# A change to a kernel

A Trainium2 kernel in raw Bass. Each change is traced through the code before it is run; then its result is given, and at the end why.

## The inputs

The reference program's inputs, by name, type and shape:

~~~text
x: float32 [4, 256, 256]
ctx_512: float32 [4, 256, 64]
g_xattn: float32 [1]
g_ffn: float32 [1]
L0_xattn_W0: float32 [8, 64, 32]
L0_xattn_a_self0: float32 [8, 32]
L0_xattn_a_neigh0: float32 [8, 32]
L0_xattn_b0: float32 [8, 32]
L0_xattn_W1: float32 [8, 256, 32]
L0_xattn_a_self1: float32 [8, 32]
L0_xattn_a_neigh1: float32 [8, 32]
L0_xattn_b1: float32 [8, 32]
L0_ffn_w_router: float32 [8, 256]
L0_ffn_wg: float32 [8, 640, 256]
L0_ffn_wu: float32 [8, 640, 256]
L0_ffn_wd: float32 [8, 256, 640]
L0_ffn_sg: float32 [2, 640, 256]
L0_ffn_su: float32 [2, 640, 256]
L0_ffn_sd: float32 [2, 256, 640]
~~~

## The kernel

This version passes the check below. Parts that the changes do not touch are left out, as marked.

~~~python
# ... lines 1 to 3 stand in the diff
F32 = mybir.dt.float32
BF16 = mybir.dt.bfloat16
U32 = mybir.dt.uint32
I32 = mybir.dt.int32
ALU = mybir.AluOpType
ACT = mybir.ActivationFunctionType
AX = mybir.AxisListType
P = 128
B, N, D = 4, 256, 256
F_IN = 64
HEADS, FO = 8, 32
E, NSH, I = 8, 2, 640
T = B * N
HV = N // P
TT = T // P
KC = D // P
IC = I // P
TOPK = 2
SLOT_TILES = TOPK * TT + E - 1
REGION = T + P
REGIONS = E + 1
ROW = D + 8
W_COL, ID_COL = D, D + 1
QUAD = 4
UNITS = HV * HEADS // QUAD
# ... lines 29 to 33 left out
GU = 2 * I
W_EXP = KC * GU + IC * D
GATE_CHUNKS = ((0, 256), (256, 256), (512, 128))
# ... lines 37 to 43 stand in the diff
PEELED = 4
ROUTED_LOOPS = (SLOT_TILES - 1 - PEELED) // SLOTS_IN
N_PARAMS = 2 * LAYERS * D + 2
QUADS = HEADS // QUAD
ORDER = ((0, 0), (1, 0), (2, 0), (0, 1), (3, 0), (1, 1), (2, 1), (3, 1))
STREAM = len(ORDER)
ALL_UNITS = STREAM * UNITS
LAST = STREAM - 1
PAIR = 2
# ... lines 53 to 67 left out
def filler_slots(w):
    if w < FIRST_FILL:
        return ()
    if w < SECOND_FILL:
        first = 2 * (w - FIRST_FILL) - 1
        return tuple((0, s) if 0 <= s < PIECES + len(DOWNS) else None for s in (first, first + 1))
# ... lines 74 to 79 stand in the diff
def build(nc, x, ctx_t, w0, w1, params, bias_t, w_router, w_experts, slots, out):
    with ExitStack() as stack:
        def sb(name, shape, dt=F32):
            return stack.enter_context(nc.sbuf_tensor(name, shape, dt))[(slice(None),) * len(shape)]
        def bank(name, shape, dt=F32):
            return stack.enter_context(nc.psum_tensor(name, shape, dt))[(slice(None),) * len(shape)]
# ... lines 86 to 92 stand in the diff
        router_w = sb("router_w", [P, KC, E])
        tanh_gates = sb("tanh_gates", [P, 2])
        hidden = sb("hidden", [P, NSH * IC * N])
        hid_shared = hidden.rearrange("p (e i n) -> p e i n", e=NSH, i=IC)
        hid = hidden[:, 0:2 * I].rearrange("p (s i) -> p s i", s=2)
        hid_t = hidden[:, 2 * I:4 * I].rearrange("p (s i n) -> p s i n", s=2, i=IC)
        gate_tanh = sb("gate_tanh", [P, 3, N])
        gate_silu = sb("gate_silu", [P, 3, N])
        y_sb = sb("y_sb", [P, HV, D])
        tile_in = sb("tile_in", [P, SLOTS_IN, ROW])
# ... lines 103 to 107 left out
        def carve(shape, dt=F32):
            n = 1
            for s in shape[1:]:
                n *= s
            n = n if dt == F32 else (n + 1) // 2
            a = scratch_at[0]
            scratch_at[0] = a + n
            assert scratch_at[0] <= E * W_EXP
            v = weights[:, a:a + n]
            if dt != F32:
                v = v.bitcast(dt)
            if len(shape) == 3:
                v = v.rearrange("p (a b) -> p a b", a=shape[1])
            return v
        x_in = [carve([P, HV, D]) if n < PAIR else sb(f"x_in{n}", [P, HV, D]) for n in range(B)]
# ... lines 123 to 133 left out
        rest = carve([P, N])
        logits = carve([P, AHEAD, QUAD * N])
        probs_t = carve([P, 2, QUAD * HV * P])
        neg_max = carve([P, AHEAD, QUAD])
        sums = carve([P, PAIR, HV * HEADS])
        o_inv = carve([P, HV * HEADS])
        invb = carve([P, QUADS, N])
        bias = carve([P, 3, LAYERS * QUADS])
        stats = [carve([P, HV, 8]) for c in range(PAIR)]
        att = carve([P, QUADS, N])
        inv_wide = att.rearrange("p a (h f) -> p (a h) f", f=FO)
# ... lines 145 to 150 stand in the diff
        def bias_col(kind, layer, quad):
            a = layer * QUADS + quad
            return bias[:, kind, a:a + 1]
        ps_z = bank("ps_z", [P, 2, 512])
        ps_pt = bank("ps_pt", [P, QUAD * HV * P])
        ps_y = ps_pt.rearrange("p (h c d) -> p h c d", h=HV, c=PAIR)
        ps_f = bank("ps_f", [P, 512])
        ps_t = bank("ps_t", [P, 512])
        ps_o = bank("ps_o", [P, 512])
        ps_gu = bank("ps_gu", [P, 512])
        ps_chunk = (ps_gu, ps_z[:, 0, :], ps_z[:, 1, :])
        ld_w0, ld_w1, ld_router = sem("ld_w0"), sem("ld_w1"), sem("ld_router")
        ld_params0, ld_params = sem("ld_params0"), sem("ld_params")
        ld_x = [sem(f"ld_x{n}") for n in range(B)]
        ld_ctx = [sem(f"ld_ctx{c}") for c in range(PAIR)]
        ld_shared = sem("ld_shared")
        ld_expert = [sem(f"ld_expert{e}") for e in range(E)]
        const_step, ident_ready = sem("const_step"), sem("ident_ready")
        pick8_ready, pick_ready, ramp_ready = sem("pick8_ready"), sem("pick_ready"), sem("ramp_ready")
        gates_ready, prod_ready, wa_step, wa_ready = sem("gates_ready"), sem("prod_ready"), sem("wa_step"), sem("wa_ready")
        dstep, bn_ready, var_ready, inv_ready, mask_ready = sem("dstep"), sem("bn_ready"), sem("var_ready"), sem("inv_ready"), sem("mask_ready")
        mask_step = sem("mask_step")
        pool_passed = sem("pool_passed")
        node_scores, feat_ready, feat_copied, parts_ready = sem("node_scores"), sem("feat_ready"), sem("feat_copied"), sem("parts_ready")
        z_ready, z_copied, bent_ready, max_ready = sem("z_ready"), sem("z_copied"), sem("bent_ready"), sem("max_ready")
        probs_ready, probs_turned = sem("probs_ready"), sem("probs_turned")
        probs_copied = sem("probs_copied")
        o_ready, o_read, exp_ready = sem("o_ready"), sem("o_read"), sem("exp_ready")
        sums_inverted, invb_turned, invb_copied = sem("sums_inverted"), sem("invb_turned"), sem("invb_copied")
        h0_ready, h1_ready, h1_turned, h1_read = sem("h0_ready"), sem("h1_ready"), sem("h1_turned"), sem("h1_read")
        ld_bias, bias_ready = sem("ld_bias"), sem("bias_ready")
        x_norm_ready, x_norm_turned, x_norm_copied = sem("x_norm_ready"), sem("x_norm_turned"), sem("x_norm_copied")
        rows_copied, router_ready, router_exped = sem("rows_copied"), sem("router_ready"), sem("router_exped")
        both_ready, ranks_ready, ranks_read = sem("both_ready"), sem("ranks_ready"), sem("ranks_read")
        sent_ready, st_rows = sem("sent_ready"), sem("st_rows")
        gu_ready, tanh_ready, silu_ready, hid_ready = sem("gu_ready"), sem("tanh_ready"), sem("silu_ready"), sem("hid_ready")
        y_ready, y_saved, st_base = sem("y_ready"), sem("y_saved"), sem("st_base")
        fill_step, st_fill, table_ready = sem("fill_step"), sem("st_fill"), sem("table_ready")
        r_gu, r_tanh, r_silu, r_hid = sem("r_gu"), sem("r_tanh"), sem("r_silu"), sem("r_hid")
        r_ht, r_htc, r_y, r_ysb = sem("r_ht"), sem("r_htc"), sem("r_y"), sem("r_ysb")
        r_ld = [sem(f"r_ld{i}") for i in range(SLOTS_IN)]
        r_xt, r_xtc, r_add = sem("r_xt"), sem("r_xtc"), sem("r_add")
        w_exp = weights.rearrange("p (e w) -> p e w", e=E + NSH)
        router_exp = sb("router_exp", [P, HV, E])
        score_r = sb("score_r", [P, HV, E])
        sel = sb("sel", [P, TOPK, HV * E])
        both_bf = sb("both_bf", [P, HV * E], BF16)
        tmp_r = sb("tmp_r", [P, HV * E])
        best = sb("best", [P, TOPK, HV])
        top_r = sb("top_r", [P, HV])
        before = sb("before", [P, HV * E])
        next_row = sb("next_row", [P, E])
        pos_f = sb("pos_f", [P, TOPK, HV])
        pos = sb("pos", [P, PAIR, TOPK, HV], U32)
        token_id = sb("token_id", [P, HV])
        fill_r = sb("fill_r", [P, E])
        tiles_r = sb("tiles_r", [P, 3, E])
        cmp_r = sb("cmp_r", [P, SLOT_TILES * E])
        start_r = sb("start_r", [P, SLOT_TILES])
        expert_f = sb("expert_f", [P, SLOT_TILES])
        expert_i = sb("expert_i", [P, SLOT_TILES], I32)
        row_i = sb("row_i", [P, SLOT_TILES], I32)
        ramp_pri = sb("ramp_pri", [P, E])
        ramp_region = sb("ramp_region", [P, E])
        ramp_128 = sb("ramp_128", [P, TT])
        ramp_tile = sb("ramp_tile", [P, SLOT_TILES])
# ... lines 217 to 224 left out
        def _(sp):
            def load_ctx(n):
                sp.dma_start(ctx_sb[n % PAIR][0:F_IN, :], ctx_t[n]).then_inc(ld_ctx[n % PAIR], 16)
            def load_x(n):
                sp.dma_start(x_in[n], x[n * N:(n + 1) * N, :].rearrange("(h p) d -> p h d", p=P)).then_inc(ld_x[n], 16)
# ... lines 230 to 237 left out
            sp.dma_start(w1_sb, w1.rearrange("(k p) n -> p k n", p=P)).then_inc(ld_w1, 16)
            sp.dma_start(bias[:, 0, :], bias_t).then_inc(ld_bias, 16)
            sp.dma_start(router_w, w_router.rearrange("(k p) e -> p k e", p=P)).then_inc(ld_router, 16)
            for n in range(PAIR, B):
                load_x(n)
            for n in range(PAIR, B):
                sp.wait_ge(feat_ready, n - PAIR + 1)
                load_ctx(n)
            sp.dma_start(w_exp[:, E:E + NSH, :], w_experts[E:E + NSH].rearrange("e p w -> p e w")).then_inc(ld_shared, 16)
            sp.wait_ge(fill_step, 3)
            fill = pad_row.rearrange("p (o r) -> p o r", o=1).to_broadcast([P, REGION // P, ROW])
            for e in range(REGIONS):
                sp.dma_start(slots[e * REGION:(e + 1) * REGION, :].rearrange("(k p) r -> p k r", p=P), fill).then_inc(st_fill, 16)
            sp.dma_start(out[T:T + P, :], zero_row).then_inc(st_fill, 16)
            for e in range(E - LATE):
# ... lines 253 to 258 stand in the diff
            sp.wait_ge(table_ready, 1)
            def load_tile(j, slot):
                row = sp.value_load(row_i[0:1, bass.ds(j, 1)], min_val=0, max_val=REGION * REGIONS - P)
                sp.dma_start(tile_in[:, slot, :], slots[bass.ds(row, P), :]).then_inc(r_ld[slot], 16)
            for j in range(SLOTS_IN):
                load_tile(j, j)
            FULL = SLOT_TILES // SLOTS_IN - 1
            with sp.Fori(1, 1 + FULL) as q:
                for s in range(SLOTS_IN):
                    j = SLOTS_IN * q + s
                    sp.wait_ge(r_add, 16 * (j - SLOTS_IN + 1))
                    load_tile(j, s)
            for j in range(SLOTS_IN * (1 + FULL), SLOT_TILES):
                sp.wait_ge(r_add, 16 * (j - SLOTS_IN + 1))
                load_tile(j, j % SLOTS_IN)
            sp.wait_ge(r_add, 16 * SLOT_TILES)
        @block.gpsimd
        def _(pool):
# ... lines 277 to 291 left out
            pool.memset(ones_bf, 1.0).then_inc(ramp_ready, 1)
            pool.memset(below, 1.0).then_inc(const_step, 1)
            pool.wait_ge(const_step, 5)
            pool.affine_select(out=below, in_=below, compare_op=ALU.is_gt, fill=0.0, base=0,
                               pattern=[[1, P]], channel_multiplier=-1).then_inc(ramp_ready, 1)
            for ramp, step, first, mult in ((ramp_pri, -1, E, 0), (ramp_128, P, 0, 0), (ramp_tile, 1, 0, 0),
                                            (ramp_region, REGION, 0, 0), (next_row, REGION, 0, 0), (token_id, P, 0, 1)):
                pool.iota(ramp, pattern=[[step, ramp.shape[1]]], base=first, channel_multiplier=mult,
                          allow_small_or_imprecise_dtypes=True).then_inc(ramp_ready, 1)
            pool.memset(zero_row, 0.0).then_inc(fill_step, 1)
            pool.memset(pad_row, 0.0).then_inc(fill_step, 1)
# ... lines 303 to 319 stand in the diff
                for k in range(TOPK):
# ... lines 321 to 327 stand in the diff
                    pool.tensor_scalar(mask[n][:, half, :], x_in[n][:, half, :], stats[c][:, half, 6:7], stats[c][:, half, 7:8],
                                       ALU.subtract, ALU.mult).then_inc(mask_step, 1)
                pool.wait_ge(mask_step, HV * (n + 1))
                pool.tensor_scalar(mask[n], mask[n], 1.0, MASK, ALU.subtract, ALU.mult).then_inc(mask_ready, 1)
            for n in range(B):
# ... lines 333 to 339 left out
                                           w1_sb[:, k, :].rearrange("p (s h f) -> p s h f", s=1, h=HEADS).to_broadcast([P, SIDES, HEADS, FO]),
                                           a_of[:, 1], ALU.mult).then_inc(prod_ready, 1)
            for n in range(B):
                if n == 2:
                    pool.wait_ge(st_fill, 16 * (REGIONS + 1))
                    send_rows(0, 0)
# ... lines 346 to 352 stand in the diff
            def add_tile(j, slot, y_slot):
                pool.wait_ge(r_ysb, j + 1)
                pool.sem_inc(pool_passed, 1)
                pool.indirect_dma_start(
                    out=out, out_offset=bass.IndirectOffsetOnAxis(ap=tile_in[:, slot, ID_COL:ID_COL + 1].bitcast(U32), axis=0),
                    in_=y_sb[:, y_slot, :], in_offset=None, compute_op=ALU.add).then_inc(r_add, 16)
                pool.wait_ge(r_add, 16 * (j + 1))
            with pool.Fori(0, SLOT_TILES // SLOTS_IN) as q:
                for s in range(SLOTS_IN):
                    add_tile(SLOTS_IN * q + s, s, s % 2)
            for j in range(SLOT_TILES - SLOT_TILES % SLOTS_IN, SLOT_TILES):
                add_tile(j, j % SLOTS_IN, j % 2)
        @block.tensor
        def _(pe):
# ... lines 367 to 402 left out
            def scores(w):
                L, u = w // UNITS, w % UNITS
                half, quad = u // 2, u % 2
                v = parts_t[L % PAIR]
                if u == 0:
                    pe.wait_ge(parts_ready, L + 1)
                if w > 0:
                    pe.wait_ge(z_copied, w)
                for pair in range(QUAD // 2):
                    h = quad * QUAD + 2 * pair
                    pe.matmul(ps_z[:, pair, :], v[0:PART_ROWS, half * P:(half + 1) * P],
                              pick_self[0:PART_ROWS, h:h + 2, :], start=True, stop=False, skip_group_check=True)
                    for i in range(2):
                        mm = pe.matmul(ps_z[:, pair, i * N:(i + 1) * N], pick_neigh[0:PART_ROWS, h + i, :],
                                       v[0:PART_ROWS, :], start=False, stop=True, skip_group_check=True)
                mm.then_inc(z_ready, 1)
# ... lines 419 to 425 left out
            def weigh(w):
                L, u = w // UNITS, w % UNITS
                half, quad = u // 2, u % 2
# ... lines 429 to 442 left out
            def turn_rows(src, done):
                for half in range(HV):
                    for k in range(KC):
                        mm = pe.transpose(ps_t[:, (k * HV + half) * P:(k * HV + half + 1) * P],
                                          src[:, half, k * P:(k + 1) * P], ident)
                mm.then_inc(done, 1)
            def spread_inverse(L):
# ... lines 450 to 453 left out
                for quad in range(QUADS):
                    for half in range(HV):
                        a = half * HEADS + quad * QUAD
                        v = inv_wide[:, a:a + QUAD, :].rearrange("p h f -> p (h f)")
                        mm = pe.transpose(ps_f[:, quad * N + half * P:quad * N + (half + 1) * P], v, ident)
                mm.then_inc(invb_turned, 1)
            def turn_h1(L):
                n = ORDER[L][0]
                pe.wait_ge(h1_ready, n + 1)
                for half in range(HV):
                    for quad in range(QUADS):
                        mm = pe.transpose(ps_t[:, half * D + quad * P:half * D + (quad + 1) * P],
                                          elu[L % PAIR][:, quad, half * P:(half + 1) * P], ident)
# ... lines 467 to 473 stand in the diff
                    for k in range(KC):
                        mm = pe.matmul(dst[:, half * E:(half + 1) * E], x_norm_t[n % PAIR][:, k, half * P:(half + 1) * P],
                                       router_w[:, k, :], start=(k == 0), stop=(k == KC - 1))
                mm.then_inc(router_ready, 1)
            def ranks(n, dst):
                pe.wait_ge(both_ready, n + 1)
                first, second = both_bf[:, 0:E], both_bf[:, E:2 * E]
                pe.matmul(dst[:, 0:E], below, first, start=True, stop=True)
                pe.matmul(dst[:, E:2 * E], below, second, start=True, stop=False)
                pe.matmul(dst[:, E:2 * E], ones_bf, first, start=False, stop=True)
                pe.matmul(dst[:, 2 * E:3 * E], ones_bf, first, start=True, stop=False)
                pe.matmul(dst[:, 2 * E:3 * E], ones_bf, second, start=False, stop=True).then_inc(ranks_ready, 1)
            def gate_up(n, i, dst):
                base = (E + i // IC) * W_EXP
                for part, col in enumerate(gate_col(i % IC)):
                    for k in range(KC):
                        a = base + k * GU + col
                        mm = pe.matmul(dst[:, part * N:(part + 1) * N], weights[:, a:a + P],
                                       x_norm_t[n % PAIR][:, k, :], start=(k == 0), stop=(k == KC - 1))
                mm.then_inc(gu_ready, 1)
            def down(n, half, e, dst):
                for i in range(IC):
                    a = (E + e) * W_EXP + KC * GU + i * D
                    mm = pe.matmul(dst, hid_shared[:, e, i, half * P:(half + 1) * P], weights[:, a:a + D],
# ... lines 498 to 510 stand in the diff
                    gate_up(n, piece, ps_gu)
                else:
                    half, e = DOWNS[piece - PIECES]
                    if piece == PIECES:
                        pe.wait_ge(hid_ready, PIECES * (n + 1))
                    down(n, half, e, ps_gu[:, half * D:(half + 1) * D])
# ... lines 517 to 520 left out
            features(0)
            pe.wait_ge(pick_ready, 2)
# ... lines 523 to 530 stand in the diff
                slots_now = filler_slots(w)
                turn(w)
                if u == 2 and second_layer(L - 1):
                    pe.wait_ge(parts_ready, min(L + 2, STREAM))
                    if w > PLACE_FIRST:
                        pe.wait_ge(ranks_read, 1)
# ... lines 537 to 539 left out
                if slots_now and slots_now[0]:
# ... lines 541 to 549 left out
                if w == PLACE_FIRST:
                    pe.wait_ge(parts_ready, STREAM)
                    ranks(0, ps_t)
                if slots_now and slots_now[1]:
                    filler(slots_now[1])
# ... lines 555 to 558 left out
                if u == 0 and w + UNITS < ALL_UNITS:
                    scores(w + UNITS)
# ... lines 561 to 585 stand in the diff
            pe.wait_ge(invb_copied, STREAM)
            ranks(1, ps_f)
            shared_piece(1, FILLED + 1)
            pe.wait_ge(x_norm_copied, 3)
            turn_h1(LAST)
            for i in range(FILLED + 2, PIECES):
                shared_piece(1, i)
                if i == FILLED + 2:
# ... lines 594 to 615 stand in the diff
                if not isinstance(j, int) or j >= 1:
                    pe.wait_ge(r_xtc, j)
                for k in range(KC):
                    mm = pe.transpose(ps_t[:, k * P:(k + 1) * P], tile_in[:, r % SLOTS_IN, k * P:(k + 1) * P], ident)
                mm.then_inc(r_xt, 1)
            def gate_chunk(q, r, c, off):
                j = SLOTS_IN * q + r
                c0, cw = GATE_CHUNKS[c]
# ... lines 624 to 631 left out
                mm.then_inc(r_gu, 1)
# ... lines 633 to 635 left out
            def turn_hidden(q, r):
                j = SLOTS_IN * q + r
                pe.wait_ge(r_hid, 3 * j + 3)
                if not isinstance(j, int) or j >= 1:
                    pe.wait_ge(r_htc, j)
                for i in range(IC):
                    mm = pe.transpose(ps_pt[:, i * P:(i + 1) * P], hid[:, r % 2, i * P:(i + 1) * P], ident)
                mm.then_inc(r_ht, 1)
            def down_tile(q, r):
                j = SLOTS_IN * q + r
                off = expert_at(q, r)
                pe.wait_ge(r_htc, j + 1)
                if not isinstance(j, int) or j >= 1:
                    pe.wait_ge(r_ysb, j)
                for i in range(IC):
                    mm = pe.matmul(ps_o[:, 0:D], hid_t[:, r % 2, i, :],
                                   weights[:, bass.ds(off + (KC * GU + i * D), D)], start=(i == 0), stop=(i == IC - 1))
                mm.then_inc(r_y, 1)
            def step(q, r):
                s = SLOTS_IN * q + r
                inner = not isinstance(s, int)
# ... lines 657 to 680 stand in the diff
            act.dma_start(w0_sb[0:F_IN, :], w0).then_inc(ld_w0, 16)
            act.dma_start(ctx_sb[0][0:F_IN, :], ctx_t[0]).then_inc(ld_ctx[0], 16)
# ... lines 683 to 688 left out
            act.activation(tanh_gates, gates, ACT.Tanh).then_inc(gates_ready, 1)
# ... lines 690 to 694 left out
            def copy_scores(w):
                act.wait_ge(z_ready, w + 1)
                act.activation(logits[:, w % AHEAD, :], ps_z.rearrange("p a n -> p (a n)"), ACT.Copy).then_inc(z_copied, 1)
            def exponent(w):
                L, u = w // UNITS, w % UNITS
                act.wait_ge(max_ready, w + 1)
                for i in range(QUAD):
                    v = logits[:, w % AHEAD, i * N:(i + 1) * N]
                    s = u * QUAD + i
                    ins = act.activation(v, v, ACT.Exp, bias=neg_max[:, w % AHEAD, i:i + 1], scale=-1.0,
                                         accum_out=sums[:, L % PAIR, s:s + 1])
                ins.then_inc(probs_ready, 1)
            def copy_turned(w):
                act.wait_ge(probs_turned, w + 1)
                act.activation(probs_t[:, w % 2, :], ps_pt, ACT.Copy).then_inc(probs_copied, 1)
# ... lines 710 to 719 left out
            def copy_x_norm(n):
                act.wait_ge(x_norm_turned, n + 1)
                act.activation(x_norm_t[n % PAIR].rearrange("p k n -> p (k n)"), ps_t, ACT.Copy).then_inc(x_norm_copied, 1)
            def router_exponent(n, src):
# ... lines 724 to 726 left out
                act.activation(router_exp, src[:, 0:HV * E].rearrange("p (a e) -> p a e", a=HV), ACT.Exp, scale=-1.0).then_inc(router_exped, 1)
            def tanh_piece(n, i, s):
                act.wait_ge(gu_ready, PIECES * n + i + 1)
                act.activation(gate_tanh[:, s, :], ps_chunk[s][:, 0:N], ACT.Tanh, scale=0.5).then_inc(tanh_ready, 1)
            def store_base(n):
                act.wait_ge(y_saved, n + 1)
                act.dma_start(out[n * N:(n + 1) * N, :].rearrange("(h p) d -> p h d", p=P), y_sb).then_inc(st_base, 16)
# ... lines 734 to 742 stand in the diff
                if w + 3 < ALL_UNITS:
                    copy_scores(w + 3)
                if u == 0 and L > 0:
                    copy_inverse(L - 1)
                if w in COPY_X_NORM:
# ... lines 748 to 768 stand in the diff
            elu_exponent(LAST)
            for i in range(FILLED + 1, PIECES):
                shared_tanh(1, i)
                if i == FILLED + 2:
# ... lines 773 to 775 left out
            for n in range(PAIR, B):
                for i in range(PIECES):
# ... lines 778 to 784 stand in the diff
            def step(q, r):
# ... lines 786 to 802 stand in the diff
                    step(q, r)
            for s in range(PEELED + SLOTS_IN * ROUTED_LOOPS, SLOT_TILES + 1):
                step(0, s)
        @block.vector
        def _(dve):
# ... lines 808 to 830 left out
            def row_stats(src, c, nth):
                for half in range(HV):
                    dve.bn_stats(stats[c][:, half, 0:6], src[:, half, :]).then_inc(bn_ready, 1)
# ... lines 834 to 837 left out
                dve.tensor_scalar(stats[c][:, :, 7:8], stats[c][:, :, 7:8], EPS, None, ALU.add).then_inc(var_ready, 1)
# ... lines 839 to 850 left out
            def mask_max(w):
# ... lines 852 to 855 left out
                dve.wait_ge(z_copied, w + 1)
# ... lines 857 to 869 left out
            def divide(L):
# ... lines 871 to 873 left out
                dve.tensor_tensor(att, ps_o.rearrange("p (a n) -> p a n", a=QUADS), invb, ALU.mult).then_inc(o_read, 1)
# ... lines 875 to 885 left out
            def add_attention(n):
                dve.wait_ge(h1_turned, n + 1)
                dve.scalar_tensor_tensor(out=x_in[n], in0=ps_t.rearrange("p (h d) -> p h d", h=HV), scalar=tanh_gates[:, 0:1],
                                         in1=x_in[n], op0=ALU.mult, op1=ALU.add).then_inc(h1_read, 1)
                dve.wait_ge(h1_read, n + 1)
                row_stats(x_in[n], n % PAIR, B + n)
# ... lines 892 to 901 stand in the diff
                dve.scalar_tensor_tensor(out=gate_silu[:, s, 0:w], in0=gate_tanh[:, s, 0:w], scalar=1.0, in1=gate,
                                         op0=ALU.add, op1=ALU.mult).then_inc(ready_silu, 1)
# ... lines 904 to 906 left out
            def shared_piece(n, i, s):
                silu_up(PIECES * n + i, tanh_ready, silu_ready, hid_ready, s, N, ps_chunk[s][:, 0:N],
                        ps_chunk[s][:, N:2 * N], hid_shared[:, i // IC, i % IC, :])
            def save_base(n, src):
                dve.wait_ge(y_ready, n + 1)
                if n > 0:
                    dve.wait_ge(st_base, 16 * n)
                dve.scalar_tensor_tensor(out=y_sb, in0=src, scalar=tanh_gates[:, 1:2], in1=x_in[n],
                                         op0=ALU.mult, op1=ALU.add).then_inc(y_saved, 1)
# ... lines 916 to 936 left out
            def place(n, src):
                c = n % PAIR
                link(dve.tensor_tensor(top_r, best[:, 0, :], best[:, 1, :], ALU.add))
# ... lines 940 to 942 left out
                dve.tensor_tensor(next_row, next_row, src[:, HV * E:(HV + 1) * E], ALU.add).then_inc(ranks_read, 1)
                dve.wait_ge(ranks_read, n + 1)
# ... lines 945 to 953 stand in the diff
                dve.tensor_copy(pos[:, c, :, :], pos_f).then_inc(sent_ready, 1)
            def make_table():
                ev = cmp_r[:, 0:E * TT].rearrange("p (e t) -> p e t", e=E)
                link(dve.tensor_tensor(fill_r, next_row, ramp_region, ALU.subtract))
                link(dve.tensor_tensor(ev, fill_r.rearrange("p (e o) -> p e o", o=1).to_broadcast([P, E, TT]),
                                       ramp_128.rearrange("p (o t) -> p o t", o=1).to_broadcast([P, E, TT]), ALU.is_gt))
# ... lines 960 to 967 left out
                ramp_over = ramp_tile.rearrange("p (t o) -> p t o", o=1).to_broadcast([P, SLOT_TILES, E])
                link(dve.tensor_tensor(cv, over_tiles(tiles_r[:, prev, :], SLOT_TILES), ramp_over, ALU.is_le))
                link(dve.tensor_reduce(expert_f, cv, AX.X, ALU.add))
                dve.tensor_scalar(expert_i, expert_f, float(E - 1), None, ALU.min)
                link(dve.tensor_tensor(cv, cv, over_tiles(tiles_r[:, 0, :], SLOT_TILES), ALU.mult))
                link(dve.tensor_reduce(start_r, cv, AX.X, ALU.add))
                link(dve.tensor_tensor(start_r, ramp_tile, start_r, ALU.subtract))
                link(dve.tensor_scalar(start_r, start_r, float(P), None, ALU.mult))
                dve.scalar_tensor_tensor(out=row_i, in0=expert_f, scalar=float(REGION), in1=start_r,
# ... lines 977 to 985 stand in the diff
            mask_max(0)
            mask_stats(1)
# ... lines 988 to 990 left out
            for w in range(ALL_UNITS):
                L, u = w // UNITS, w % UNITS
                slots_now = filler_slots(w)
# ... lines 994 to 1008 left out
                if w == 2:
                    project_second(2)
                    dve.wait_ge(gates_ready, 1)
                    dve.wait_ge(ramp_ready, RAMPS)
# ... lines 1013 to 1043 left out
            save_base(1, ps_y[:, :, 1, :])
            for n in range(PAIR, B):
                for i in range(PIECES):
# ... lines 1047 to 1050 left out
                        choose(3, 1)
                    if n == PAIR and i == 6:
                        place(3, ps_o)
# ... lines 1054 to 1060 stand in the diff
                        ps_chunk[c][:, cw:2 * cw], hid[:, r % 2, c0:c0 + cw])
            def scale_output(q, r):
                j = SLOTS_IN * q + r
                dve.wait_ge(r_y, j + 1)
                if not isinstance(j, int) or j >= 2:
                    dve.wait_ge(r_add, 16 * (j - 1))
                dve.tensor_scalar(y_sb[:, r % 2, :], ps_o[:, 0:D], tile_in[:, r % SLOTS_IN, W_COL:W_COL + 1], None, ALU.mult
                                  ).then_inc(r_ysb, 1)
# ... lines 1069 to 1082 stand in the diff
                    step(q, r)
            for s in range(PEELED + SLOTS_IN * ROUTED_LOOPS, SLOT_TILES + 2):
                step(0, s)
def kernel(x, ctx_512, g_xattn, g_ffn, L0_xattn_W0, L0_xattn_a_self0, L0_xattn_a_neigh0, L0_xattn_b0,
           L0_xattn_W1, L0_xattn_a_self1, L0_xattn_a_neigh1, L0_xattn_b1, L0_ffn_w_router, L0_ffn_wg,
           L0_ffn_wu, L0_ffn_wd, L0_ffn_sg, L0_ffn_su, L0_ffn_sd):
    import numpy as np
    import concourse.bacc as bacc
    from concourse import mybir
    from concourse.bass_utils import run_bass_kernel_spmd
# ... lines 1093 to 1097 left out
        for c0, cw in GATE_CHUNKS:
# ... lines 1099 to 1116 left out
    args = {n: nc.dram_tensor(n, a.shape, mybir.dt.from_np(a.dtype), kind="ExternalInput").ap()
            for n, a in arrays.items()}
    args["slots"] = nc.dram_tensor("slots", (REGIONS * REGION, ROW), mybir.dt.float32, kind="Internal").ap()
    args["out"] = nc.dram_tensor("out", (T + P, D), mybir.dt.float32, kind="ExternalOutput").ap()
# ... lines 1121 to 1123 left out
~~~

## The check

Each version is built for the chip and then run in the instruction-level simulator with its race detector on. The run must end, and the outputs must be finite and agree with the reference within bounds. A version can fail by a data race, a semaphore race, a deadlock, NaN or inf, wrong values, a read of memory that it has not written, or a refusal by the build. The simulator fills memory that was never written with NaN and refuses most reads of bytes that still belong to an earlier tile.

## Change 1, to the kernel above

~~~diff
--- before.py
+++ after.py
@@ -1,3 +1,4 @@
+import itertools
 from contextlib import ExitStack
 import concourse.bass as bass
 from concourse import mybir
@@ -37,7 +38,7 @@
 PARTS = 3
 SIDES = 2
 PART_ROWS = 32 * PARTS
-RAMPS = 12
+RAMPS = 16
 PIECES = NSH * IC
 DOWNS = ((0, 0), (0, 1), (1, 0), (1, 1))
 SLOTS_IN = 6
@@ -74,6 +75,8 @@
     first = 2 * (w - SECOND_FILL) - 1
     return tuple((1, s) if s >= 0 else None for s in (first, first + 1))
 FILLED = 2 * (ALL_UNITS - SECOND_FILL) - 1
+def piece_bank(n, i):
+    return (PIECES * (n - 1) + i) % 3 if n > 0 else 0
 def gate_col(i):
     c0, cw = GATE_CHUNKS[i * P // 256]
     return 2 * c0 + i * P - c0, 2 * c0 + cw + i * P - c0
@@ -86,7 +89,7 @@
         def sem(name):
             return stack.enter_context(nc.semaphore(name))
         weights = sb("weights", [P, (E + NSH) * W_EXP])
-        rows = [[sb(f"rows{c}{k}", [P, HV, ROW]) for k in range(TOPK)] for c in range(PAIR)]
+        late_rows = [[sb(f"rows{n}{k}", [P, HV, ROW]) for k in range(TOPK)] for n in range(PAIR, B)]
         x_norm_t = [sb(f"x_norm_t{c}", [P, KC, N]) for c in range(PAIR)]
         att_exp = sb("att_exp", [P, HV, D])
         ident = sb("ident", [P, P])
@@ -145,6 +148,7 @@
         elu = [carve([P, QUADS, N]) for c in range(PAIR)]
         h0_t = [carve([P, KC, N]) for n in range(PAIR)] + [
             v.rearrange("p (k n) -> p k n", k=KC) for v in (spare_in[:, 2 * HV * D:3 * HV * D], spare_t)]
+        rows = [[carve([P, HV, ROW]) for k in range(TOPK)] for n in range(PAIR)] + late_rows
         wa_prod = [att_exp] + elu
         a_of = params_sb[:, 0:2 * LAYERS * D].rearrange("p (l s h f) -> p l s h f", l=LAYERS, s=SIDES, h=HEADS)
         gates = params_sb[:, 2 * LAYERS * D:2 * LAYERS * D + 2]
@@ -253,6 +257,7 @@
                 sp.dma_start(w_exp[:, e, :], w_experts[e]).then_inc(ld_expert[e], 16)
             sp.wait_ge(x_norm_ready, HV * B)
             sp.wait_ge(y_saved, PAIR)
+            sp.wait_ge(st_rows, 16 * TOPK * HV * PAIR)
             for e in range(E - LATE, E):
                 sp.dma_start(w_exp[:, e, :], w_experts[e]).then_inc(ld_expert[e], 16)
             sp.wait_ge(st_rows, 16 * TOPK * TT)
@@ -303,17 +308,17 @@
             pool.wait_ge(fill_step, 2)
             pool.iota(pad_row[:, ID_COL:ID_COL + 1].bitcast(I32), pattern=[[0, 1]], base=T,
                       channel_multiplier=1).then_inc(fill_step, 1)
-            for c in range(PAIR):
+            for n in range(B):
                 for k in range(TOPK):
-                    pool.memset(rows[c][k][:, :, ID_COL + 1:ROW], 0.0).then_inc(ramp_ready, 1)
+                    pool.memset(rows[n][k][:, :, ID_COL + 1:ROW], 0.0).then_inc(ramp_ready, 1)
             def power(nth, c):
                 pool.wait_ge(var_ready, nth + 1)
                 pool.tensor_tensor(stats[c][:, :, 7:8], stats[c][:, :, 7:8], minus_half.rearrange("p (a o) -> p a o", o=1),
                                    ALU.pow).then_inc(inv_ready, 1)
-            def copy_rows(n, c):
+            def copy_rows(n):
                 pool.wait_ge(x_norm_ready, HV * n + HV)
                 pool.sem_inc(pool_passed, 1)
-                pool.tensor_copy(rows[c][1][:, :, 0:D], rows[c][0][:, :, 0:D]).then_inc(rows_copied, 1)
+                pool.tensor_copy(rows[n][1][:, :, 0:D], rows[n][0][:, :, 0:D]).then_inc(rows_copied, 1)
             def send_rows(n, c):
                 pool.wait_ge(sent_ready, n + 1)
                 pool.sem_inc(pool_passed, 1)
@@ -321,7 +326,7 @@
                     for half in range(HV):
                         pool.indirect_dma_start(
                             out=slots, out_offset=bass.IndirectOffsetOnAxis(ap=pos[:, c, k, half:half + 1], axis=0),
-                            in_=rows[c][k][:, half, :], in_offset=None).then_inc(st_rows, 16)
+                            in_=rows[n][k][:, half, :], in_offset=None).then_inc(st_rows, 16)
             def make_mask(n, c):
                 pool.wait_ge(inv_ready, n + 1)
                 for half in range(HV):
@@ -346,7 +351,7 @@
                 if n == 3:
                     send_rows(1, 1)
                 power(B + n, n % PAIR)
-                copy_rows(n, n % PAIR)
+                copy_rows(n)
             for n in range(PAIR, B):
                 send_rows(n, n % PAIR)
             pool.wait_ge(st_base, 16 * B)
@@ -467,7 +472,7 @@
                 mm.then_inc(h1_turned, 1)
             def turn_x_norm(n):
                 pe.wait_ge(x_norm_ready, HV * (n + 1))
-                turn_rows(rows[n % PAIR][0], x_norm_turned)
+                turn_rows(rows[n][0], x_norm_turned)
             def router(n, dst):
                 pe.wait_ge(x_norm_copied, n + 1)
                 for half in range(HV):
@@ -498,13 +503,25 @@
                                    start=(e == 0 and i == 0), stop=(e == NSH - 1 and i == IC - 1))
                 if half == HV - 1 and e == NSH - 1:
                     mm.then_inc(y_ready, 1)
+            def shared_piece(n, i):
+                m = PIECES * (n - 1) + i
+                if i == 0:
+                    pe.wait_ge(x_norm_copied, n + 1)
+                if m == 0:
+                    pe.wait_ge(y_saved, 1)
+                if m == 1:
+                    pe.wait_ge(z_copied, ALL_UNITS)
+                if m >= 3:
+                    pe.wait_ge(hid_ready, PIECES * n + i - 2)
+                gate_up(n, i, ps_chunk[piece_bank(n, i)])
             def filler(slot):
                 n, piece = slot
+                if n > 0:
+                    shared_piece(n, piece)
+                    return
                 if piece == 0:
                     pe.wait_ge(ld_shared, 16)
                     pe.wait_ge(x_norm_copied, n + 1)
-                    if n > 0:
-                        pe.wait_ge(y_saved, n)
                 if piece < PIECES:
                     if piece > 0:
                         pe.wait_ge(hid_ready, PIECES * n + piece)
@@ -523,8 +540,8 @@
             scores(0)
             score_nodes(1)
             scores(1)
+            scores(2)
             features(1)
-            scores(2)
             scores(3)
             for w in range(ALL_UNITS):
                 L, u = w // UNITS, w % UNITS
@@ -561,25 +578,13 @@
                 if w in TURN_X_NORM:
                     pe.wait_ge(h1_read, TURN_X_NORM[w] + 1)
                     turn_x_norm(TURN_X_NORM[w])
-            def shared_piece(n, i):
-                m = PIECES * (n - 1) + i - FILLED
-                if i == 0:
-                    pe.wait_ge(x_norm_copied, n + 1)
-                if m == 0:
-                    pe.wait_ge(hid_ready, PIECES + FILLED)
-                if m == 1:
-                    pe.wait_ge(z_copied, ALL_UNITS)
-                if m >= 3:
-                    pe.wait_ge(hid_ready, PIECES * n + i - 2)
-                gate_up(n, i, ps_chunk[m % 3])
-            def shared_down(n, e):
+            def shared_down(n, e, half):
                 pe.wait_ge(hid_ready, PIECES * n + IC * (e + 1))
-                if e == 0:
+                if e == 0 and half == 0:
                     pe.wait_ge(probs_copied, ALL_UNITS)
                     if n > PAIR:
                         pe.wait_ge(y_saved, n - 1)
-                for half in range(HV):
-                    down(n, half, e, ps_y[:, half, n % PAIR, :])
+                down(n, half, e, ps_y[:, half, n % PAIR, :])
             weigh(ALL_UNITS - 1)
             turn_x_norm(2)
             shared_piece(1, FILLED)
@@ -594,22 +599,23 @@
                     pe.wait_ge(ranks_read, 2)
                     router(2, ps_f)
             turn_x_norm(3)
-            shared_down(1, 0)
+            for half in range(HV):
+                shared_down(1, 0, half)
             pe.wait_ge(o_read, STREAM)
             ranks(2, ps_o)
-            shared_down(1, 1)
+            for half in range(HV):
+                shared_down(1, 1, half)
             pe.wait_ge(router_exped, 3)
             router(3, ps_f)
-            for n in range(PAIR, B):
-                for i in range(PIECES):
-                    shared_piece(n, i)
-                    if n == PAIR and i == 5:
-                        pe.wait_ge(ranks_read, 3)
-                        ranks(3, ps_o)
-                for e in range(NSH):
-                    shared_down(n, e)
-            for e in range(E):
-                pe.wait_ge(ld_expert[e], 16)
+            for i in range(PIECES):
+                shared_piece(2, i)
+                if i == 5:
+                    pe.wait_ge(ranks_read, 3)
+                    ranks(3, ps_o)
+            for e, half in itertools.product(range(NSH), range(HV)):
+                shared_down(2, e, half)
+            for i in range(PIECES):
+                shared_piece(3, i)
             def turn_in(q, r):
                 j = SLOTS_IN * q + r
                 pe.wait_ge(r_ld[r % SLOTS_IN], 16 * (q + r // SLOTS_IN + 1))
@@ -657,24 +663,31 @@
                 off = expert_at(q, r) if inner or s < SLOT_TILES else None
                 if off is not None:
                     gate_chunk(q, r, 0, off)
-                if inner or s >= 2:
-                    down_tile(q, r - 2)
+                if inner or s + 1 < SLOT_TILES:
+                    turn_in(q, r + 1)
+                if inner or s >= 1:
+                    turn_hidden(q, r - 1)
                 if off is not None:
                     gate_chunk(q, r, 1, off)
                     gate_chunk(q, r, 2, off)
-                if inner or s + 1 < SLOT_TILES:
-                    turn_in(q, r + 1)
-                if inner or 1 <= s <= SLOT_TILES:
-                    turn_hidden(q, r - 1)
+                if inner or s >= 1:
+                    down_tile(q, r - 1)
+            for half in range(HV):
+                shared_down(3, 0, half)
+            shared_down(3, 1, 0)
             pe.wait_ge(table_ready, 1)
+            turn_in(0, 0)
+            shared_down(3, 1, 1)
+            for e in range(E):
+                pe.wait_ge(ld_expert[e], 16)
+            step(0, 0)
             pe.wait_ge(y_saved, B)
-            turn_in(0, 0)
-            for s in range(PEELED):
+            for s in range(1, PEELED):
                 step(0, s)
             with pe.Fori(0, ROUTED_LOOPS) as q:
                 for r in range(PEELED, PEELED + SLOTS_IN):
                     step(q, r)
-            for s in range(PEELED + SLOTS_IN * ROUTED_LOOPS, SLOT_TILES + 2):
+            for s in range(PEELED + SLOTS_IN * ROUTED_LOOPS, SLOT_TILES + 1):
                 step(0, s)
         @block.scalar
         def _(act):
@@ -734,9 +747,9 @@
             copy_features(0)
             copy_scores(0)
             copy_scores(1)
+            exponent(0)
+            copy_scores(2)
             copy_features(1)
-            copy_scores(2)
-            exponent(0)
             for w in range(ALL_UNITS):
                 L, u = w // UNITS, w % UNITS
                 slots_now = filler_slots(w)
@@ -748,21 +761,21 @@
                     copy_x_norm(COPY_X_NORM[w])
                 if u == 2 and 2 <= L + 1 < STREAM:
                     copy_features(L + 1)
-                copy_turned(w)
                 if w + 1 < ALL_UNITS:
                     exponent(w + 1)
                 if slots_now and slots_now[0] and slots_now[0][1] < PIECES:
-                    tanh_piece(slots_now[0][0], slots_now[0][1], 0)
+                    tanh_piece(*slots_now[0], piece_bank(*slots_now[0]))
                 if u == 1 and L > 0:
                     elu_exponent(L - 1)
+                copy_turned(w)
                 if w in COPY_X_NORM:
                     router_exponent(COPY_X_NORM[w], ps_t)
                 if slots_now and slots_now[1] and slots_now[1][1] < PIECES:
-                    tanh_piece(slots_now[1][0], slots_now[1][1], 0)
+                    tanh_piece(*slots_now[1], piece_bank(*slots_now[1]))
                 if w == SECOND_FILL:
                     store_base(0)
             def shared_tanh(n, i):
-                tanh_piece(n, i, (PIECES * (n - 1) + i - FILLED) % 3)
+                tanh_piece(n, i, piece_bank(n, i))
             copy_inverse(LAST)
             copy_x_norm(2)
             shared_tanh(1, FILLED)
@@ -778,7 +791,10 @@
                     shared_tanh(n, i)
                     if i == 0:
                         store_base(n - 1)
-            store_base(B - 1)
+            def tanh_chunk(s, c):
+                cw = GATE_CHUNKS[c][1]
+                act.wait_ge(r_gu, 3 * s + c + 1)
+                act.activation(gate_tanh[:, c, 0:cw], ps_chunk[c][:, 0:cw], ACT.Tanh, scale=0.5).then_inc(r_tanh, 1)
             def copy_in(q, r):
                 act.wait_ge(r_xt, SLOTS_IN * q + r + 1)
                 act.activation(tile_t[:, r % 2, :, :].rearrange("p a b -> p (a b)"), ps_t[:, 0:D], ACT.Copy).then_inc(r_xtc, 1)
@@ -786,17 +802,20 @@
                 s = SLOTS_IN * q + r
                 inner = not isinstance(s, int)
                 if inner or s < SLOT_TILES:
-                    for c, (c0, cw) in enumerate(GATE_CHUNKS):
-                        act.wait_ge(r_gu, 3 * s + c + 1)
-                        act.activation(gate_tanh[:, c, 0:cw], ps_chunk[c][:, 0:cw], ACT.Tanh, scale=0.5).then_inc(r_tanh, 1)
+                    tanh_chunk(s, 0)
                 if inner or s + 1 < SLOT_TILES:
                     copy_in(q, r + 1)
                 if inner or s >= 1:
                     act.wait_ge(r_ht, s)
                     act.activation(hid_t[:, (r - 1) % 2, :, :].rearrange("p a b -> p (a b)"), ps_pt[:, 0:I], ACT.Copy
                                    ).then_inc(r_htc, 1)
+                if inner or s < SLOT_TILES:
+                    tanh_chunk(s, 1)
+                    tanh_chunk(s, 2)
             copy_in(0, 0)
-            for s in range(PEELED):
+            step(0, 0)
+            store_base(B - 1)
+            for s in range(1, PEELED):
                 step(0, s)
             with act.Fori(0, ROUTED_LOOPS) as q:
                 for r in range(PEELED, PEELED + SLOTS_IN):
@@ -892,10 +911,8 @@
             def normalise(n):
                 c = n % PAIR
                 dve.wait_ge(inv_ready, B + n + 1)
-                if n >= PAIR:
-                    dve.wait_ge(st_rows, 16 * TOPK * HV * (n - PAIR + 1))
                 for half in range(HV):
-                    dve.tensor_scalar(rows[c][0][:, half, 0:D], x_in[n][:, half, :], stats[c][:, half, 6:7], stats[c][:, half, 7:8],
+                    dve.tensor_scalar(rows[n][0][:, half, 0:D], x_in[n][:, half, :], stats[c][:, half, 6:7], stats[c][:, half, 7:8],
                                       ALU.subtract, ALU.mult).then_inc(x_norm_ready, 1)
             def silu_up(n, ready_tanh, ready_silu, ready_hid, s, w, gate, up, dst):
                 dve.wait_ge(ready_tanh, n + 1)
@@ -945,9 +962,9 @@
                 dve.wait_ge(rows_copied, n + 1)
                 for k in range(TOPK):
                     link(dve.tensor_tensor(best[:, k, :], best[:, k, :], top_r, ALU.mult))
-                    dve.tensor_scalar(rows[c][k][:, :, W_COL:W_COL + 1], best[:, k, :].rearrange("p (t o) -> p t o", o=1),
+                    dve.tensor_scalar(rows[n][k][:, :, W_COL:W_COL + 1], best[:, k, :].rearrange("p (t o) -> p t o", o=1),
                                       tanh_gates[:, 1:2], None, ALU.mult)
-                    dve.tensor_copy(rows[c][k][:, :, ID_COL:ID_COL + 1].bitcast(I32), token_id.rearrange("p (t o) -> p t o", o=1))
+                    dve.tensor_copy(rows[n][k][:, :, ID_COL:ID_COL + 1].bitcast(I32), token_id.rearrange("p (t o) -> p t o", o=1))
                     link(dve.tensor_tensor(sel[:, k, :], sel[:, k, :], before, ALU.mult))
                     link(dve.tensor_reduce(pos_f[:, k, :], te(sel[:, k, :]), AX.X, ALU.add))
                 link(dve.tensor_scalar(token_id, token_id, float(N), None, ALU.add))
@@ -977,9 +994,9 @@
                                          op0=ALU.mult, op1=ALU.add).then_inc(table_ready, 1)
             def filled_piece(slot):
                 if slot and slot[1] < PIECES:
-                    shared_piece(slot[0], slot[1], 0)
+                    shared_piece(*slot, piece_bank(*slot))
             def tail_piece(n, i):
-                shared_piece(n, i, (PIECES * (n - 1) + i - FILLED) % 3)
+                shared_piece(n, i, piece_bank(n, i))
             project_first()
             mask_stats(0)
             split_scores(0)
@@ -1054,7 +1071,6 @@
                     if n == PAIR and i == 7:
                         make_table()
                 save_base(n, ps_y[:, :, n % PAIR, :])
-            dve.wait_ge(st_base, 16 * B)
             def hidden_chunk(q, r, c):
                 c0, cw = GATE_CHUNKS[c]
                 silu_up(3 * (SLOTS_IN * q + r) + c, r_tanh, r_silu, r_hid, c, cw, ps_chunk[c][:, 0:cw],
@@ -1069,14 +1085,16 @@
             def step(q, r):
                 s = SLOTS_IN * q + r
                 inner = not isinstance(s, int)
-                if inner or s < SLOT_TILES:
-                    hidden_chunk(q, r, 0)
                 if inner or s >= 2:
                     scale_output(q, r - 2)
                 if inner or s < SLOT_TILES:
+                    hidden_chunk(q, r, 0)
                     hidden_chunk(q, r, 1)
                     hidden_chunk(q, r, 2)
-            for s in range(PEELED):
+            for s in range(2):
+                step(0, s)
+            dve.wait_ge(st_base, 16 * B)
+            for s in range(2, PEELED):
                 step(0, s)
             with dve.Fori(0, ROUTED_LOOPS) as q:
                 for r in range(PEELED, PEELED + SLOTS_IN):
~~~

### Trace

1. The hunks, in order:
- `itertools` is imported, and RAMPS goes from 12 to 16.
- `piece_bank` replaces the m%3 forms and also serves the n=1 fillers, so those now use ps_gu and both ps_z banks.
- `rows` becomes four pairs. n=0,1 are carved from `weights`; n=2,3 are `late_rows`.
- SP gains `wait_ge(st_rows, 16 * TOPK * HV * PAIR)` before the LATE expert loads.
- Pool memsets eight rows tensors. copy_rows and send_rows index rows by n, while pos stays indexed by c.
- PE: shared_piece moves up, scores(2) precedes features(1), shared_down takes a half, and the shared tail and routed steps are reordered.
- ACT: startup is reordered, copy_turned and the tanh chunks move, and store_base(3) comes after step(0,0).
- DVE: normalise loses its st_rows wait, place uses rows[n], scale_output moves first, and the st_base wait comes after two steps.

2. RAMPS. The rows memsets go from PAIR*TOPK = 4 increments to B*TOPK = 8, and 12+4 = 16. The count agrees.

3. Space. `late_rows` holds four [P, 2, 264] tensors, the same as the old rows. The carve adds 4*528 = 2112 floats under an assertion of 30720. The carve's start and some members are left out, so the total cannot be formed.

4. Startup. Can `exponent(0)` before `copy_scores(2)` block? It needs max_ready 1 from mask_max(0), which DVE runs directly after split_scores(0) and which needs z_copied 1. PE scores(2) needs z_copied 2, and both of those copies precede exponent(0). features(1) follows without feeding either. No cycle appears in the printed lines.

5. ACT main loop. copy_turned(w) now comes after a tanh that needs PE filler slot 0 of w. PE ends the loop with `weigh(ALL_UNITS - 1)` outside it, so the loop weighs w-1 at trip w and does not need probs_copied w+1 before the filler. Lines 537 to 549 are left out; the printed lines show no cycle.

6. Fillers on ps_z. Piece m=1 waits z_copied 32. The slots are (1,0) at SECOND_FILL and (1,1) one trip later. The tail's event at i == FILLED+2 needs FILLED ≤ 7, so SECOND_FILL ≥ 28 and m=1 runs at w ≥ 29. ACT does copy_scores(31) at w=28. Satisfiable, and ps_z is free by then. For m=3 (n=1, i=3) hid_ready 11 means piece 0 was consumed; for n=2, i=0 (m=10) hid_ready 18 means piece 7 of n=1, the same bank, was consumed. For m=0, y_saved 1 frees ps_gu. Bank reuse holds.

7. Shared-to-routed handoff. Both `shared_down(3, 1, half)` calls wait hid_ready 40, so every ps_chunk bank is consumed before gate_chunk(0,0). turn_in(0,0) writes ps_t after x_norm_copied 4. step(0,0) touches neither ps_pt nor ps_o, and y_saved 4 is waited before step 1 writes ps_pt with turn_hidden. DVE writes hid only after r_gu, hence after the shared downs, since the Trainium skill's TensorE page says matmuls complete in program order. y_sb is first overwritten at DVE step 2, after st_base 64. ACT issues store_base(3) after step(0,0), which needs no y_saved, so there is no deadlock.

8. Routed loop. SLOT_TILES = 23 and ROUTED_LOOPS = 18//6 = 3, covering s = 4..21, with a tail of 22, 23 on PE and ACT and 22, 23, 24 on DVE. At s=10, PE runs chunk 0, turn_in 11, turn_hidden 9 (r_hid 30), chunks 1 and 2, then down 9, which needs r_htc 10 and r_ysb 9. ACT's hidden copy waits r_ht 10 between tanh 0 and tanh 1, matching PE. DVE scales 8 first and needs r_y 9, from PE step 9. At s=23 PE turns and downs tile 22; DVE scales it at s=24. Counts close.

9. Removed st_rows wait. The old normalise(2) waited 64 and normalise(3) waited 128. Were rows the only buffer guarded? send_rows also reads `ap=pos[:, c, k, half:half + 1]`, and place still writes `dve.tensor_copy(pos[:, c, :, :], pos_f)` with c = n % PAIR. So place(2) overwrites the pos[:, 0] that the four DMAs of send_rows(0) use, and place(3) overwrites pos[:, 1]. Formerly the DVE's waits of 64 and 128 preceded these.

10. What orders place(2) after those DMAs now? `dve.wait_ge(rows_copied, n + 1)` with 3: Pool does copy_rows(2) after issuing send_rows(0). That proves issue, not completion. The Trainium skill's DMA page gives the full completion semaphore as the ordering an author has. If the offsets count as read by the Pool instruction at issue, this chain would suffice; if they belong to the transfer, nothing printed closes it. Lines 940 to 942 of place are left out.

11. New SP wait of 128. send_rows(0) and (1) give eight DMAs, 128 increments. Can send_rows(2) contribute? Before, copy_rows(3) waited x_norm_ready 8, behind DVE's 128 wait, so send_rows(2) began only with 128 landed. That chain is gone. send_rows(2) needs sent_ready 3 only. Suppose seven DMAs are done and the eighth lacks increments: the ninth's early completions lift st_rows to 128. The DMA page warns of exactly this for two DMAs in flight on one semaphore, since the engines finish independently. SP then loads LATE experts over scratch while the last indirect DMA may still read carved rows[1][1]. y_saved 2 and x_norm_ready 8 say nothing about st_rows.

12. Other accesses to carved rows: PE's turn_x_norm(0) and (1) read them before x_norm_copied and the shared work that leads to y_saved 2, so those reads are closed. DVE's writes of columns W and ID precede sent_ready.

13. Weighing. The loop counts, banks and handoffs close. The removed waits leave the pos overwrite ordered only behind issue, and leave the 128 wait open to later increments, with the rows reads unordered against the LATE loads. The pos overwrite by place(2) is met first. A report on st_rows as a semaphore race is the next candidate. The remaining chance of a pass rests on offsets being taken at issue and on in-order treatment of one queue. The forecast is a data race.

Verdict before the run: it fails with a data race (chance of passing: 40 in 100).

### Result

The version failed with a data race.

~~~text
RaceCondition: Single-core race (core 0)
WRITE(pos) without proper synchronization with prior op READ(pos) that updates st_rows to 16, but this WRITE only waited on st_rows >= 0.
Prior Instruction I-505 :  PL DMACopy out=[dt.float32@slots_set:[[264, 10368], [1, 264]]] in=[dt.float32@weights_set+27758:[[38400, 128], [1, 264]], dt.uint32@pos_set:[[8, 128], [1, 1]], R[Pool_last_index_503]] queue=qPoolDynamic mode=Copy oob_is_err=True cce_op=AluOpType.bypass single_packet=False ant_dge_precooked=False  update:S[st_rows]+=16
Current Instruction I-4841 : DVE TensorCopy wait:S[dstep]>=122 out=[dt.uint32@pos_set:[[8, 128], [1, 4]]] in=[dt.float32@pos_f_set:[[4, 128], [1, 4]]]  update:S[sent_ready]++1
~~~

## Trying a fix

Steps 9 and 10 found this: I-505 is a `send_rows` DMA reading `pos`; I-4841 is `place`'s write, waiting `dstep` 122 but `st_rows` 0. A plane per n removes reuse. Step 11's open `st_rows` count on SP needs Pool to wait for 128 before `send_rows(2)`.

~~~diff
--- before.py
+++ after.py
@@ -206,5 +206,5 @@
         next_row = sb("next_row", [P, E])
         pos_f = sb("pos_f", [P, TOPK, HV])
-        pos = sb("pos", [P, PAIR, TOPK, HV], U32)
+        pos = sb("pos", [P, B, TOPK, HV], U32)
         token_id = sb("token_id", [P, HV])
         fill_r = sb("fill_r", [P, E])
@@ -326,5 +326,5 @@
                     for half in range(HV):
                         pool.indirect_dma_start(
-                            out=slots, out_offset=bass.IndirectOffsetOnAxis(ap=pos[:, c, k, half:half + 1], axis=0),
+                            out=slots, out_offset=bass.IndirectOffsetOnAxis(ap=pos[:, n, k, half:half + 1], axis=0),
                             in_=rows[n][k][:, half, :], in_offset=None).then_inc(st_rows, 16)
             def make_mask(n, c):
@@ -353,4 +353,5 @@
                 power(B + n, n % PAIR)
                 copy_rows(n)
+            pool.wait_ge(st_rows, 16 * TOPK * HV * PAIR)
             for n in range(PAIR, B):
                 send_rows(n, n % PAIR)
@@ -969,5 +970,5 @@
                     link(dve.tensor_reduce(pos_f[:, k, :], te(sel[:, k, :]), AX.X, ALU.add))
                 link(dve.tensor_scalar(token_id, token_id, float(N), None, ALU.add))
-                dve.tensor_copy(pos[:, c, :, :], pos_f).then_inc(sent_ready, 1)
+                dve.tensor_copy(pos[:, n, :, :], pos_f).then_inc(sent_ready, 1)
             def make_table():
                 ev = cmp_r[:, 0:E * TT].rearrange("p (e t) -> p e t", e=E)
~~~

Each `place` now writes offsets that no earlier DMA reads. Eight DMAs give exactly 128 before Pool issues the ninth, so SP's 128 cannot count later increments, and its 256 stays whole. Pool waits only on DMAs it has already issued, so no cycle arises. `pos` grows by 16 bytes per partition; carved rows start at 27758 and end at 29870, below 30720. The left-out lines and reordered tail could still hide a fault, but a pass is likelier. Chance of passing: 85 in 100.

The patched version passed the check.

The run confirms that the patched version passes; it was not run on a chip. The planes of `pos` cure the reported overwrite. Pool's wait closes step 11's count, but no run tested it alone, and it gives up any overlap of `send_rows(2)` with the first eight scatters. "needs Pool to wait" is too strong: a separate semaphore for them would also do. "16 bytes" is wrong: `pos` grows by 8 four-byte elements, 32 bytes.

## Why change 1 failed

The deciding rule, that a scatter's offsets count as read until its semaphore rises, comes from the message. Before the change, `normalise(2)` waited for `st_rows` 64, ahead of `place(2)` on the DVE, and so protected the offsets.

Whether a chip is harmed is unclear. The DMA page has Q7 cores compute descriptors before data moves. If the offsets are last read within the instruction, the `rows_copied` chain might suffice.

The trace in hindsight. Steps 9 and 10 decided it. The result settles step 10's open question for the checker, not for a chip.

Step 11 is false in "send_rows(2) needs sent_ready 3 only": on the Pool queue it also follows `copy_rows(3)`, which waits for `x_norm_ready` 8. The open count that the step finds still stands by the DMA page, since that wait says nothing of completed scatters and a ninth scatter's increments can fill the SP wait for 128. No run shows it. The patched version lacks it, because Pool issues the ninth scatter only after 8 × 16 = 128 has arrived; later increments are then ordered after those that the SP wait counts.

Steps 3, 4, 5 and 10 touched left-out lines and said so in 3, 5 and 10; step 4 only limited itself to printed lines.

To carry over. When a change multiplies one buffer and drops its reuse wait, list every operand of the DMAs behind that wait, the indirect offsets included, and check that no later write can reach any of them before those DMAs complete, whether by its own copy or by a wait that orders it. If the removed wait also kept later DMAs from starting, recheck other thresholds on the same semaphore.
